# A change to a kernel

A Trainium2 kernel in raw Bass. Each change is traced through the code before it is run; then its result is given, and at the end why.

## The inputs

From the reference program:

~~~python
kernel_name = 'mk_adaln_d1_jaxref_r4_93bb07'
~~~

The reference program's inputs, by name, type and shape:

~~~text
L0_attn_x: float32 [4, 1024, 256]
L0_attn_Wq: float32 [256, 256]
L0_attn_Wk: float32 [256, 256]
L0_attn_Wv: float32 [256, 256]
L0_attn_Wo: float32 [256, 256]
L0_ffn_gate_w: float32 [16, 256]
L0_ffn_w_gate: float32 [16, 256, 128]
L0_ffn_w_up: float32 [16, 256, 128]
L0_ffn_w_down: float32 [16, 128, 256]
L0_ffn_ws_gate: float32 [256, 128]
L0_ffn_ws_up: float32 [256, 128]
L0_ffn_ws_down: float32 [128, 256]
L0_c: float32 [4, 256]
L0_wmod: float32 [256, 1536]
~~~

## The kernel

This version passes the check below. Parts that the changes do not touch are left out, as marked.

~~~python
from contextlib import ExitStack
import concourse.bass as bass
from concourse import mybir
ALU = mybir.AluOpType
ACT = mybir.ActivationFunctionType
AX = mybir.AxisListType
F32 = mybir.dt.float32
BF16 = mybir.dt.bfloat16
I32 = mybir.dt.int32
U32 = mybir.dt.uint32
ds = bass.ds
SP, PE = mybir.EngineType.SP, mybir.EngineType.PE
P = 128
MASKED = -1e30
# ... lines 15 to 21 stand in the diff
    NE, _, M = w_gate.shape
    H, SINKS, WINDOW = 16, 4, 128
    DH = D // H
    SCALE = DH ** -0.5
    TOPK, ROUTE_SCALE = 2, 2.5
    C = D // P
    CH = H // C
    HG = H // 4
    TPB = T // P
    TILES = B * TPB
    GROUP = 4
    GPB = TPB // GROUP
    CAP = B * T // P + 1
# ... lines 35 to 47 stand in the diff
        def sb(name, shape, dt=F32):
            return ctx.enter_context(nc.sbuf_tensor(name, shape, dt))
        def sem(name):
            return ctx.enter_context(nc.semaphore(name))
        slots = nc.dram_tensor("slots", (ROWS, DX), F32, kind="Internal").ap()
        ys = nc.dram_tensor("ys", (TOPK * B * T + NPAD * P, D), F32, kind="Internal").ap()
        mod_rows_out = nc.dram_tensor("mod_rows_out", (B, 4 * D), F32, kind="Internal").ap()
        bank = [ctx.enter_context(nc.psum_tensor(f"bank{i}", [P, 512], F32)) for i in range(8)]
        ident = sb("ident", [P, P])
        ident_b = sb("ident_b", [P, P], BF16)
        before_b = sb("before_b", [P, P], BF16)
        ones_b = sb("ones_b", [P, P], BF16)
# ... lines 60 to 65 left out
        expert_row = sb("expert_row", [P, NE])
# ... lines 67 to 71 left out
        h_flat = h_sb[:].rearrange("p j d -> p (j d)")
# ... lines 73 to 85 left out
        w_gu = sb("w_gu", [P, NE * C * 2 * M])
# ... lines 87 to 92 left out
        wmod_flat = wmod_sb[:].rearrange("p c n -> p (c n)")
        kt_bd = wmod_flat[:, 0:H * P].rearrange("p (c i n) -> p c i n", c=C, i=CH)
        mod_col = sb("mod_col", [P, 2 * C * B])
        GA, SB_, CB, GB = range(4)
# ... lines 97 to 104 left out
        xs = sb("xs", [P, TILES * D])
# ... lines 106 to 146 left out
        sg = sb("sg", [P, UNROLL, M])
        act_sb = sb("act_sb", [P, UNROLL, M])
        act_t = sb("act_t", [P, UNROLL, P])
        logit = sb("logit", [P, TPB, NE])
        top_v = sb("top_v", [P, TPB, 8])
        top_i = sb("top_i", [P, TPB, 8], U32)
        top_if = sb("top_if", [P, GROUP, TOPK])
# ... lines 154 to 160 stand in the diff
        slot_i = sb("slot_i", [P, TOPK, TPB], I32)
        val_all = sb("val_all", [P, TOPK, TILES])
        e_neg = sb("e_neg", [P, TOPK * TILES])
# ... lines 164 to 183 stand in the diff
        xt = p_flat[:, 0:UNROLL * DX].rearrange("p (k d) -> p k d", d=DX)
# ... lines 185 to 194 stand in the diff
        col_ready mod_out mod_in sm_gate_ps sm_gate_sb
        sm_veps sm_rs sm_xnr sm_chain sm_hr sm_proj sm_vps sm_kqr sm_vr sm_log sm_sub sm_exp sm_ptp sm_ptr
        sm_ops sm_or sm_otp sm_otr sm_out sm_done
        at_ch at_xn at_xnt at_h at_q at_k at_v at_qs at_ks at_vs at_log at_sub
        at_exp at_pt at_pts at_o at_on at_ot at_ots at_out at_x
# ... lines 200 to 216 stand in the diff
            return mod_bc[:, ds(b * (4 * D) + kind * D, n * D)]
        class Chain:
            def __init__(self, eng, s, i=0, per=0, at=0):
                self.eng, self.s, self.i, self.per, self.n = eng, s, i, per, at
            def done(self, ins, alone=False):
                ins.then_inc(self.s, 1)
                self.n += 1
                wait = wait_apart if alone else type(self.eng).wait_ge
                wait(self.eng, self.s, self.i * self.per + self.n)
        def wait_apart(eng, s, value):
            eng.wait_ge(s, value)
            if not isinstance(value, int):
                eng.sem_inc(S["waited_apart"], 1)
        def pad_rows(j):
            return pads[:, 2 * j:2 * j + DX]
        def pad_experts(eng, engine, first):
            rows = nc.values_load_multi_w_load_instructions(
                misc[0:1, first:first + NE // 2], (engine,), min_val=0, max_val=ROWS - P,
                skip_runtime_bounds_check_because="a count of at most all tokens, on its expert's first row")[1]
# ... lines 236 to 242 stand in the diff
            return nc.values_load_multi_w_load_instructions(
                tab[0:1, ds(first, n)], (engine,), min_val=0, max_val=top,
                skip_runtime_bounds_check_because="the experts' numbers and tiles are clamped where the table is made")[1]
        block = ctx.enter_context(nc.Block())
        @block.sync
        def _(sp):
# ... lines 249 to 259 left out
            for b in range(B):
                dst = xs[:, b * TPB * D:(b + 1) * TPB * D].rearrange("p (j d) -> p j d", d=D)
                sp.dma_start(dst, x[b].rearrange("(j p) d -> p j d", p=P)).then_inc(ld_x[b], 16)
                if b == 0:
                    sp.dma_start(w_route[:, :, NE:NE + M], chunks(ws_gate)).then_inc(S["ld_ws"], 16)
                    sp.dma_start(w_route[:, :, NE + M:NR], chunks(ws_up)).then_inc(S["ld_ws"], 16)
# ... lines 266 to 269 left out
            for b in range(B):
                sp.dma_start(mod_bc[:, b * 4 * D:(b + 1) * 4 * D],
                             mod_rows_out[b:b + 1, :].to_broadcast([P, 4 * D])).then_inc(S["mod_in"], 16)
            sp.wait_ge(S["sm_done"], 1)
            for b in range(B):
                sp.wait_ge(ld_x[b], 16)
# ... lines 276 to 278 left out
            gu = w_gu[:].rearrange("p (c e m) -> p e c m", c=C, m=2 * M)
            for n, w in enumerate((w_gate, w_up)):
                for c in range(C):
                    sp.dma_start(gu[:, :, c, n * M:(n + 1) * M],
# ... lines 283 to 285 left out
            sp.wait_ge(S["const"], N_CONST)
            for s in range(SPARE):
                r = (NE * CAP + s) * P
                sp.dma_start(slots[r:r + P, :], pad_rows(NE + s)).then_inc(S["pad_dmas"], 16)
            sp.wait_ge(S["tables"], 1)
            pad_experts(sp, SP, 0)
            sp.wait_ge(S["tables"], 2)
            last4, fours = tile_count(sp)
            sp.wait_ge(S["pad_dmas"], 16 * (SPARE + NE))
            for s in scattered:
# ... lines 296 to 301 stand in the diff
                    rows = table(SP, TABLE + t, UNROLL, ROWS - P)
                if n > 0:
# ... lines 304 to 309 stand in the diff
                for k in range(UNROLL):
                    wait_apart(sp, ex_tr_ps[k], n)
                    wait_apart(sp, row_ready[k], n)
                    load(rows[k], k)
# ... lines 314 to 342 stand in the diff
            c.done(pool.memset(ident[:], 0.0))
            c.done(pool.affine_select(out=ident[:], in_=ident[:], pattern=[[-1, P]], compare_op=ALU.not_equal,
                                        fill=1.0, base=0, channel_multiplier=1))
            c.done(pool.memset(minus_half[:], -0.5))
            c.done(pool.memset(head_block[:], 1.0))
            c.done(pool.affine_select(out=head_block[:], in_=head_block[:], pattern=[[-SINKS, H]],
                                      compare_op=ALU.is_ge, fill=0.0, base=0, channel_multiplier=1))
            c.done(pool.affine_select(out=head_block[:], in_=head_block[:], pattern=[[SINKS, H]],
                                      compare_op=ALU.is_ge, fill=0.0, base=SINKS - 1, channel_multiplier=-1))
            c.done(pool.memset(own_rows[:], 1.0))
            c.done(pool.affine_select(out=own_rows[:], in_=own_rows[:], pattern=[[-DH, CH]],
                                      compare_op=ALU.is_ge, fill=0.0, base=0, channel_multiplier=1))
            c.done(pool.affine_select(out=own_rows[:], in_=own_rows[:], pattern=[[DH, CH]],
                                      compare_op=ALU.is_ge, fill=0.0, base=DH - 1, channel_multiplier=-1))
            c.done(pool.tensor_copy(ident_b[:], ident[:]))
            c.done(pool.memset(small_mask_b[:], 0.0))
            c.done(pool.affine_select(out=small_mask_b[:], in_=small_mask_b[:],
                                      pattern=[[-SINKS, B], [0, H], [-1, SINKS]], compare_op=ALU.is_ge,
                                      fill=MASKED, base=0, channel_multiplier=1))
            c.done(pool.affine_select(out=small_mask_b[:], in_=small_mask_b[:],
                                      pattern=[[SINKS, B], [0, H], [0, SINKS]], compare_op=ALU.is_ge,
# ... lines 364 to 368 left out
            c.done(pool.affine_select(out=causal_b[:], in_=causal_b[:], pattern=[[-1, P]], compare_op=ALU.is_ge,
                                      fill=MASKED, base=0, channel_multiplier=1))
            c.done(pool.memset(pick_rows[:], 0.0))
            c.done(pool.affine_select(out=pick_rows[:], in_=pick_rows[:], pattern=[[-1, B], [0, SINKS]],
                                      compare_op=ALU.not_equal, fill=1.0, base=0, channel_multiplier=1))
            c.done(pool.memset(before_b[:], 0.0))
            c.done(pool.affine_select(out=before_b[:], in_=before_b[:], pattern=[[-1, P]], compare_op=ALU.is_ge,
                                      fill=1.0, base=0, channel_multiplier=1))
            c.done(pool.memset(ones_b[:], 1.0))
            c.done(pool.memset(v_aug[:], 1.0))
            c.done(pool.memset(counted_b[:], 0.0))
            c.done(pool.memset(pads[:, 0:D], 0.0))
            c.done(pool.memset(pads[:, D:], -1.0))
            c.done(pool.iota(token2[:], pattern=[[2 * P, TILES]], base=0, channel_multiplier=2,
                             allow_small_or_imprecise_dtypes=True))
            c.done(pool.iota(pads[:, D::2], pattern=[[P, NPAD]], base=TOPK * B * T - 1, channel_multiplier=1,
                             allow_small_or_imprecise_dtypes=True))
            c.done(pool.memset(ones_row[:], 1.0))
            c.done(pool.iota(expert_no[:], pattern=[[1, NE]], base=0, channel_multiplier=0,
# ... lines 388 to 397 stand in the diff
                pool.tensor_tensor(rstd[:, r], veps[:, r], minus_half[:, r], ALU.pow).then_inc(S["ln_rstd"], 1)
            def scatter(j):
                for k in range(TOPK):
# ... lines 401 to 411 left out
            for b in range(B):
                rsqrt(b, 1, NORMED[1])
                if b > 0:
                    pool.wait_ge(S["slots_ready"], b * GPB)
# ... lines 416 to 418 left out
                pool.tensor_tensor(wsd_gated[:], wsd_sb[:], mbc(b, GB), ALU.mult).then_inc(S["wsd_ready"], 1)
                if b > 0:
                    scatter(GROUP + 2)
                    scatter(GROUP + 3)
# ... lines 423 to 425 left out
                pool.wait_ge(S["slots_ready"], b * GPB + 1)
# ... lines 427 to 430 left out
            pool.wait_ge(S["slots_ready"], B * GPB)
            for j in range(GROUP, TPB):
                scatter(j)
            pool.wait_ge(S["tables"], 2)
            last4, fours = tile_count(pool)
# ... lines 436 to 453 stand in the diff
            act.dma_start(wmod_sb[:], w_mod.rearrange("(c p) n -> p c n", p=P)).then_inc(S["ld_wmod"], 16)
            for b in range(B):
# ... lines 456 to 464 left out
            act.activation(sm_p[:], sm_p[:], ACT.Exp, scale=SCALE).then_inc(S["sm_exp"], 1)
# ... lines 466 to 469 left out
            act.wait_ge(S["const"], N_CONST)
# ... lines 471 to 480 left out
            def at_exp(b, g):
                act.wait_ge(S["at_sub"], b * (HG + 1) + g + 1)
                if g == HG:
                    act.activation(p_sink[:], p_sink[:], ACT.Exp, scale=SCALE).then_inc(S["at_exp"], 1)
# ... lines 485 to 497 left out
            def second_keys(b, heads):
                for i in heads:
                    last = act.activation(kt_bd[:, 1, i, :], bank[4][:, 2 * P:3 * P], ACT.Copy,
                                          scale=own_rows[:, i:i + 1])
# ... lines 502 to 553 left out
            act.wait_ge(S["tables"], 1)
            pad_experts(act, mybir.EngineType.Activation, NE // 2)
            act.activation(e_neg[:], val_all[:].rearrange("p k t -> p (k t)"), ACT.Exp, scale=-1.0)\
                .then_inc(S["e_ready"], 1)
            act.activation(silu_first[:], ones_row[0:1, 0:1], ACT.Silu)
            act.wait_ge(S["tables"], 2)
            last4, fours = tile_count(act)
            def ex_h(k, n):
                act.wait_ge(ex_tr_ps[k], n)
                copy(ht[:, k, :, :].rearrange("p c n -> p (c n)"), bank[k % 2][:, 0:D]).then_inc(ex_ht[k], 1)
            def ex_weights(k, e):
                copy(w_now[:, k % 2, :, :], w_gu[:].rearrange("p (c n) -> p c n", c=C)[:, :, ds(e, 2 * M)])\
                    .then_inc(ex_w[k], 1)
# ... lines 567 to 572 stand in the diff
            ex_weights(0, e[0])
            ex_h(0, 1)
            for t in range(SURE):
                k, n = t % UNROLL, t // UNROLL + 1
                if k == UNROLL - 1:
                    e = table(ACTE, t + 1, UNROLL, (NE - 1) * 2 * M)
# ... lines 579 to 584 stand in the diff
                for k in range(UNROLL - 1):
                    ex_weights(k + 1, e[k])
                    ex_h(k + 1, n)
                    ex_s(k, n)
# ... lines 589 to 602 stand in the diff
            def transpose(o, i):
                n = i.shape[0]
                return nc.tensor.transpose(o, i, ident[0:n, 0:n])
# ... lines 606 to 617 left out
            for s in range(2 * C):
                for k in range(C):
                    last = mm(bank[2][:, s * B:(s + 1) * B], wmod_sb[:, k, s * P:(s + 1) * P], cond_t[:, k, :],
# ... lines 621 to 653 left out
            pe.wait_ge(S["const"], N_CONST)
# ... lines 655 to 752 left out
            def gate_up(b, j, first=False):
# ... lines 754 to 757 left out
                for k in range(C):
                    last = mm(bank[1][:, 0:NR], ht[:, (j - 1) % UNROLL, k, :], w_route[:, k, :],
# ... lines 760 to 766 left out
            def down(b, j, first=False):
# ... lines 768 to 770 left out
                if not first or j >= 4:
                    pe.wait_ge(S["y_added"], b * TPB + j - 3)
                if j == 2 or j == GROUP + 2:
                    pe.wait_ge(S["rank_read"], b * GPB + j // GROUP)
                mm(bank[3][:, 0:D], act_t[:, (j - 3) % UNROLL, :], wsd_gated[:], start=True, stop=True)\
# ... lines 776 to 785 stand in the diff
                for i in range(GROUP - 1):
                    last = mm(bank[3][:, D + (i + 1) * NE:D + GROUP * NE], ones_b[:],
                              mask_b[:, i:i + 1, :].to_broadcast([P, GROUP - 1 - i, NE]), start=False,
                              stop=(i == GROUP - 2), skip_group_check=True)
# ... lines 790 to 850 left out
            down(B, 0)
            act_tr(B, 1)
# ... lines 853 to 860 stand in the diff
            def ex_tr(k, n):
                pe.wait_ge(xt_in[k], n * 16)
# ... lines 863 to 865 left out
            def ex_gu(k, n):
                pe.wait_ge(ex_ht[k], n)
                for half in range(2):
                    for c in range(C):
                        last = mm(bank[2 + k % 2][:, half * P:(half + 1) * P],
                                  w_now[:, k % 2, c, half * M:(half + 1) * M],
                                  ht[:, k, c, :], start=(c == 0), stop=(c == C - 1))
                last.then_inc(ex_gu_ps[k], 1)
            def ex_dn(k, e, n):
                pe.wait_ge(ex_act_sb[k], n)
                mm(bank[6 + k % 2][:, 0:D], act_t[:, k, :], w_dn[:, ds(e, D)], start=True, stop=True)\
                    .then_inc(ex_y_ps[k], 1)
            e = table(PE, 0, UNROLL, (NE - 1) * 2 * M)
            ex_tr(0, 1)
# ... lines 880 to 885 stand in the diff
                if k == 0 and t > 0:
                    e = table(PE, t, UNROLL, (NE - 1) * 2 * M)
            with pe.Fori(SURE // UNROLL, fours) as u:
                e = table(PE, u * UNROLL - 1, UNROLL + 1, (NE - 1) * 2 * M)
# ... lines 890 to 894 left out
            e = table(PE, last4 * UNROLL + UNROLL - 1, 1, (NE - 1) * 2 * M)
            ex_dn(UNROLL - 1, e[0], fours)
        @block.vector
        def _(dve):
# ... lines 899 to 901 left out
            def at_norm(b, at):
                at.done(v.bn_stats(at_stats[:], xcols(b * TPB + TPB - 1)), alone=True)
                at.done(v.bn_aggr(at_mv[:], at_stats[:]))
                v.tensor_scalar(at_rs[:, 0:1], at_mv[:, 1:2], EPS, None, ALU.add).then_inc(S["ln_veps"], 1)
            def at_xn(b):
                dve.wait_ge(S["ln_rstd"], norm_no(b, "a"))
                v.tensor_scalar(at_xn_sb[:], xcols(b * TPB + TPB - 1), at_mv[:, 0:1], at_rs[:, 1:2], ALU.subtract,
                                ALU.mult).then_inc(S["at_xn"], 1)
            def at_modulate(b):
                dve.wait_ge(S["at_xnt"], b + 1)
                for k in range(C):
                    v.tensor_scalar(at_ht[:, k, :], bank[7][:, k * P:(k + 1) * P],
                                    mod_col[:, ds(b + (C + k) * B, 1)], mod_col[:, ds(b + k * B, 1)],
                                    ALU.mult, ALU.add).then_inc(S["at_h"], 1)
            def at_keys(b):
                dve.wait_ge(S["at_k"], b + 1)
                v.tensor_tensor(kt_bd[:, 0, :, :], bank[5][:, 0:P].unsqueeze(1).to_broadcast([P, CH, P]),
                                own_rows[:].unsqueeze(2).to_broadcast([P, CH, P]), ALU.mult).then_inc(S["at_ks"], 1)
# ... lines 920 to 922 left out
            def at_less_max(b, g, at):
# ... lines 924 to 927 left out
                v.tensor_scalar(less_max[:, hs], m_all[:, hs], -SCALE, None, ALU.mult).then_inc(S["at_sub"], 1)
# ... lines 929 to 937 left out
            def at_add(b, at):
# ... lines 939 to 941 left out
                v.tensor_tensor(tail, tail, o_g[:], ALU.add).then_inc(S["at_x"], 1)
            def norm_stats(b, n, ln):
                r = range(TPB)[NORMED[n]]
                for j in r:
                    v.bn_stats(st[:, j, :], xcols(b * TPB + j)).then_inc(S["ln_ch"], 1)
# ... lines 947 to 954 left out
            def h_tile(b, j, first):
                dve.wait_ge(S["ln_rstd"], norm_no(b, 0 if j < 2 else 1 if j < TPB - 1 else 2))
                v.scalar_tensor_tensor(centred[:, j % 2, :], xcols(b * TPB + j), mv[:, j, 0:1], mbc(b, CB),
                                       ALU.subtract, ALU.mult).then_inc(S["h_cent"], 1)
                if not first:
                    dve.wait_ge(scattered[j // 2], b * (2 * 16 * TOPK))
                wait_apart(dve, S["h_cent"], b * TPB + j + 1)
                v.scalar_tensor_tensor(h_sb[:, j, 0:D], centred[:, j % 2, :], rstd[:, j:j + 1], mbc(b, SB_),
                                       ALU.mult, ALU.add).then_inc(S["h_ready"], 1)
            def activation(b, j):
                k = (j - 1) % TPB
                dve.wait_ge(S["tanh_ready"], b * TPB + j)
                v.scalar_tensor_tensor(act_sb[:, k % UNROLL, :], sg[:, k % UNROLL, :], 1.0, bank[1][:, NE + M:NR],
                                       ALU.add, ALU.mult).then_inc(S["act_ch"], 1)
                v.tensor_scalar(logit[:, k, :], bank[1][:, 0:NE], SATURATED, None, ALU.min)\
                    .then_inc(S["lg_ready"], 1)
                wait_apart(dve, S["act_ch"], b * TPB + j)
                v.scalar_tensor_tensor(act_sb[:, k % UNROLL, :], bank[1][:, NE:NE + M], 0.5,
                                       act_sb[:, k % UNROLL, :], ALU.mult, ALU.mult).then_inc(S["act_ready"], 1)
                wait_apart(dve, S["lg_ready"], b * TPB + j)
                v.max(top_v[:, k, :], logit[:, k, :]).then_inc(S["top_ch"], 1)
                wait_apart(dve, S["top_ch"], b * (2 * TPB) + 2 * j - 1)
                v.max_index(top_i[:, k, :], top_v[:, k, :], logit[:, k, :]).then_inc(S["top_ch"], 1)
            def add_y(b, j):
                dve.wait_ge(S["y_ps"], b * TPB + j - 2)
                x = xcols(b * TPB + j - 3)
                v.tensor_tensor(x, x, bank[3][:, 0:D], ALU.add).then_inc(S["y_added"], 1)
            def chosen(b, j):
                first = b * TPB + j - GROUP
                g = 1 if j == 0 else 0
                r = slice(g * GROUP, (g + 1) * GROUP)
                rt = Chain(dve, S["rt_ch"], b, GPB * RT_CH, -g * RT_CH)
                dve.wait_ge(S["top_ch"], b * (2 * TPB) + 2 * j)
                v.tensor_copy(val_all[:, :, ds(first, GROUP)], top_v[:, r, 0:TOPK].rearrange("p t k -> p k t"))\
                    .then_inc(S["rt_ch"], 1)
                rt.n += 1
                rt.done(v.tensor_copy(top_if[:], top_i[:, r, 0:TOPK]))
                for n in range(TOPK):
                    rt.done(v.tensor_tensor(hot[:, n, :, :], expert_no[:].unsqueeze(1).to_broadcast([P, GROUP, NE]),
                                            top_if[:, :, n:n + 1].to_broadcast([P, GROUP, NE]), ALU.is_equal))
                for col, src in ((D, token2[:, ds(first, GROUP)]), (D + 1, top_if[:, :, 0])):
                    v.tensor_copy(h_sb[:, r, col], src).then_inc(S["rt_ch"], 1)
                    rt.n += 1
                v.tensor_tensor(mask_b[:], hot[:, 0, :, :], hot[:, 1, :, :], ALU.add).then_inc(S["masks"], 1)
                dve.wait_ge(S["masks"], b * GPB + 1 - g)
                rt.done(v.tensor_reduce(mask_sum[:], mask_b[:].rearrange("p t e -> p e t"), AX.X, ALU.add))
# ... lines 1001 to 1008 stand in the diff
                wait_apart(dve, S["y_ps"], b * TPB + j - 2)
                v.tensor_tensor(place[:], bank[3][:, D:D + GROUP * NE].rearrange("p (t e) -> p t e", e=NE),
                                expert_row[:].unsqueeze(1).to_broadcast([P, GROUP, NE]), ALU.add)\
# ... lines 1012 to 1014 left out
            def placed(b, j, rt):
                g = 1 if j == 1 else 0
                dve.wait_ge(S["rank_read"], b * GPB + 1 - g)
                for n in range(TOPK):
                    rt.done(v.tensor_tensor(at_place[:, n, :, :], place[:], hot[:, n, :, :], ALU.mult))
                rt.done(v.tensor_reduce(slot_f[:], at_place[:], AX.X, ALU.add))
                r = slice(g * GROUP, (g + 1) * GROUP)
# ... lines 1022 to 1026 left out
            v.tensor_scalar(sm_rstd[:, 0:1], sm_mv[:, 1:2], EPS, None, ALU.add).then_inc(S["sm_veps"], 1)
# ... lines 1028 to 1036 left out
            for k in range(C):
                view = bank[0][:, k * 2 * NB:(k + 1) * 2 * NB].rearrange("p (n b i) -> p n b i", n=2, b=B)
                for b in range(B):
                    v.tensor_scalar(sm_h[:, k, :, b, :], view[:, :, b, :],
                                    mod_col[:, (C + k) * B + b:(C + k) * B + b + 1],
                                    mod_col[:, k * B + b:k * B + b + 1], ALU.mult, ALU.add).then_inc(S["sm_hr"], 1)
# ... lines 1043 to 1064 left out
            dve.wait_ge(S["const"], N_CONST)
# ... lines 1066 to 1073 left out
            dve.wait_ge(S["const"], N_CONST)
# ... lines 1075 to 1091 left out
            dve.wait_ge(ld_x[0], 16)
            at, ln = Chain(dve, S["at_ch"]), Chain(dve, S["ln_ch"])
# ... lines 1094 to 1105 left out
            v.tensor_tensor(sm_x1, sm_x1, sm_q, ALU.add).then_inc(S["sm_done"], 1)
            dve.wait_ge(S["mod_in"], 16 * B)
            dve.wait_ge(S["ld_ws"], 48)
            for b in range(B):
# ... lines 1110 to 1115 left out
                if not first:
                    rt = chosen(b, 0)
# ... lines 1118 to 1144 left out
                if b + 1 < B:
                    dve.wait_ge(ld_x[b + 1], 16)
                    at_norm(b + 1, at)
                    norm_stats(b + 1, 0, ln)
                rt = chosen(b, 4)
# ... lines 1150 to 1160 left out
                placed(b, 5, rt)
# ... lines 1162 to 1173 left out
            rt = chosen(B, 0)
            ranked(B, 1, rt)
            placed(B, 1, rt)
# ... lines 1177 to 1215 stand in the diff
                dve.wait_ge(ex_silu[k], n)
                v.tensor_tensor(act_t[:, k, :], bank[2 + k % 2][:, P:2 * P], sg[:, k, :], ALU.mult)\
                    .then_inc(ex_act_sb[k], 1)
            def ex_y(k, n, stored):
                dve.wait_ge(ex_y_ps[k], n)
                if stored is not None:
                    dve.wait_ge(y_out[k], stored * 16)
                v.tensor_copy(y_sb[:, k, :], bank[6 + k % 2][:, 0:D]).then_inc(ex_y_sb[k], 1)
            def rows(t, col, k, n):
# ... lines 1225 to 1236 stand in the diff
                    wait_apart(dve, y_out[k], u * 16)
                    rows(u * UNROLL + k, SURE + k, k, n)
                    ex_y((k - 2) % UNROLL, n if k >= 2 else u, u if k >= 2 else u - 1)
# ... lines 1240 to 1254 stand in the diff
        "L0_ffn_w_up", "L0_ffn_w_down", "L0_ffn_ws_gate", "L0_ffn_ws_up", "L0_ffn_ws_down", "L0_c", "L0_wmod"]
_OUTS = [((4, 1024, 256), "float32")]
def kernel(**inputs):
# ... lines 1258 to 1272 left out
    got = tuple(r.results[0][f"out_{i}_dram"] for i in range(len(_OUTS)))
    return got[0]
~~~

## The check

Each version is built for the chip and then run in the instruction-level simulator with its race detector on. The run must end, and the outputs must be finite and agree with the reference within bounds. A version can fail by a data race, a semaphore race, a deadlock, NaN or inf, wrong values, a read of memory that it has not written, or a refusal by the build. The simulator fills memory that was never written with NaN and refuses most reads of bytes that still belong to an earlier tile.

## Change 1, to the kernel above

~~~diff
--- before.py
+++ after.py
@@ -15,7 +15,6 @@
 EPS = 1e-5
 SATURATED = 16.6355
 UNROLL = 4
-SPARE = 2 * UNROLL
 def bass_adaln_attention_moe(nc, x, wq, wk, wv, wo, gate_w, w_gate, w_up, w_down, ws_gate, ws_up,
                              ws_down, cond, w_mod, out):
     B, T, D = x.shape
@@ -35,13 +34,18 @@
     MAX_TILES = (B * T * TOPK - NE) // P + NE
     MAX_TILES += -MAX_TILES % UNROLL
     MIN_TILES = B * T * TOPK // P
+    SURE = MIN_TILES + UNROLL
+    SPARE = SURE + 2 * UNROLL - MIN_TILES
     TABLE = MAX_TILES + UNROLL
     ROWS = (NE * CAP + SPARE) * P
     NB = B * SINKS
     DA = DH + 1
     DX = D + 2
     NPAD = NE + SPARE
-    SURE = MIN_TILES - UNROLL
+    HALVES = B * GPB
+    SEG = HALVES * NE
+    PER_HALF = GROUP * P * TOPK // P
+    ROUND = 2.0 ** 23
     NR = NE + 2 * M
     assert WINDOW == P and D == 2 * P and M == P and H * SINKS == 64
     with ExitStack() as ctx:
@@ -154,7 +158,7 @@
         hot = sb("hot", [P, TOPK, GROUP, NE])
         mask_b = sb("mask_b", [P, GROUP, NE], BF16)
         mask_sum = sb("mask_sum", [P, NE])
-        counted_b = sb("counted_b", [P, 2, NE], BF16)
+        counted_b = sb("counted_b", [P, HALVES + 1, NE], BF16)
         place = sb("place", [P, GROUP, NE])
         at_place = sb("at_place", [P, TOPK, GROUP, NE])
         slot_f = sb("slot_f", [P, TOPK, GROUP])
@@ -164,20 +168,22 @@
         score = sb("score", [P, TOPK, TILES])
         total = sb("total", [P, TILES])
         w_tok = sb("w_tok", [P, TOPK * TILES])
-        steps_no = sb("steps_no", [P, TABLE])
-        row_no = sb("row_no", [P, CAP - 1])
-        n_e = sb("n_e", [P, NE])
-        over = sb("over", [P, NE, CAP - 1])
-        nt_e = sb("nt_e", [P, NE])
-        ones_row = sb("ones_row", [P, NE])
-        end_e = sb("end_e", [P, NE])
+        tile_no = sb("tile_no", [P, 1])
+        ones_row = sb("ones_row", [P, SEG])
+        seg_step = sb("seg_step", [P, SEG])
         tile_e = sb("tile_e", [P, TABLE])
-        jump = sb("jump", [1, NE])
-        past = wmod_flat[:, 0:TABLE * NE].rearrange("p (t e) -> p t e", e=NE)
-        past_jump = wmod_flat[0:1, TABLE * NE:2 * TABLE * NE].rearrange("p (t e) -> p t e", e=NE)
-        past_rows = sb("past_rows", [1, TABLE])
-        n_over = sb("n_over", [1, MAX_TILES // UNROLL])
-        n_fours = sb("n_fours", [1, 1])
+        table_mem = [wmod_flat[:, n * 2 * P:n * 2 * P + 2 * P] for n in range(6)]
+        seg_c = table_mem[0][:, 0:SEG]
+        seg_k = table_mem[1][:, 0:NE + SEG]
+        seg_n = table_mem[2][:, 0:SEG]
+        seg_end = table_mem[3][:, 0:SEG]
+        seg_at = table_mem[4][:, 0:SEG + 1]
+        seg_sel = table_mem[5].rearrange("p (n s) -> p n s", n=2)
+        seg_jump = table_mem[0][:, SEG:2 * SEG]
+        seg_sum = sb("seg_sum", [P, 2])
+        seg_val = sb("seg_val", [P, 2])
+        seg_diag = sb("seg_diag", [P, 2, P], BF16)
+        n_fours = sb("n_fours", [1, 2])
         silu_first = sb("silu_first", [1, 1])
         tab = sb("tab", [1, 2 * TABLE], I32)
         misc = sb("misc", [1, NE + 1], I32)
@@ -185,10 +191,24 @@
         pt_flat = pt_win[:].rearrange("p h n -> p (h n)")
         y_sb = pt_flat[:, 0:UNROLL * D].rearrange("p (k d) -> p k d", d=D)
         row_i = sb("row_i", [P, SURE + UNROLL], I32)
-        QUAD = 4
-        RING = NE * C * 2 * M // (QUAD * TOPK * D)
-        LAST_QUAD = TILES - QUAD
-        got = w_gu[:].rearrange("p (t n d) -> p t n d", n=TOPK, d=D)
+        PAIR = 2
+        PAIRS = TILES // PAIR
+        AHEAD = 2 * (HALVES - 2)
+        got_mem = [h_flat[:, n * 1024:(n + 1) * 1024] for n in range(2)]
+        got_mem += [wmod_flat[:, n * 1024:(n + 1) * 1024] for n in range(3)] + [pt_flat[:, 1024:2048]]
+        RING = len(got_mem)
+        got_mem = [got_mem[p % RING] for p in range(AHEAD)]
+        got_mem += [w_gu[:, n * 1024:(n + 1) * 1024] for n in range(PAIRS - AHEAD)]
+        got_pair = [m.rearrange("p (t n d) -> p t n d", t=PAIR, n=TOPK) for m in got_mem]
+        LAG = 2 * UNROLL
+        def half_loaded(h):
+            return (h + 1) * PER_HALF + NE
+        def weigh_at(t):
+            d, odd = divmod(t - half_loaded(0) - LAG - 2, 2)
+            return d if d >= 0 and not odd and d < TILES else None
+        def first_bank(d):
+            return bank[4] if d < HEAD else bank[d % 2]
+        HEAD = sum(weigh_at(t) is not None for t in range(SURE))
         names = """
         ld_cond ld_wmod ld_small ld_wqk ld_wv ld_ws ld_exp x_small pad_dmas
         const setup_t cond_ready mod_ps mod_rows mod_ready col_ps
@@ -200,17 +220,20 @@
         ln_ch ln_veps ln_rstd h_cent h_ready wsd_ready
         tr_ps tr_sb gu_ps tanh_ready act_ch act_ready aps_ready act_t_sb y_ps y_added lg_ready top_ch rt_ch masks rank_ps
         rank_read slots_ready
-        cnt_ps tb tables waited_apart e_ready part_ready both_ready gated_ready out_ready saved
+        cnt_ps seg_ready seg_ps tb tables waited_apart e_ready part_ready both_ready gated_ready out_ready saved
         """.split()
         S = {n: sem(n) for n in names}
         ld_x = [sem(f"ld_x{b}") for b in range(B)]
         (xt_in, ex_tr_ps, ex_ht, ex_gu_ps, ex_silu, ex_act_sb, ex_w, ex_y_ps, ex_y_sb, row_ready,
-         y_out, got_in) = [
+         y_out) = [
             [sem(f"{n}{k}") for k in range(UNROLL)] for n in """
             xt_in ex_tr_ps ex_ht ex_gu_ps ex_silu ex_act_sb ex_w ex_y_ps ex_y_sb row_ready
-            y_out got_in""".split()]
+            y_out""".split()]
         scattered = [sem(f"scattered{j}") for j in range(0, TPB, 2)]
-        got_last = ld_x
+        got_in = [sem(f"got_in{r}") for r in range(RING)]
+        got_last = ld_x[0:PAIR]
+        def got(d, n):
+            return got_pair[d // PAIR][:, d % PAIR, n, :]
         def xcols(t):
             return xs[:, ds(t * D, D)]
         def mbc(b, kind, n=1):
@@ -236,7 +259,7 @@
             for j, row in enumerate(rows):
                 eng.dma_start(slots[ds(row, P), :], pad_rows(first + j)).then_inc(S["pad_dmas"], 16)
         def tile_count(eng):
-            last4 = eng.value_load(misc[0:1, NE:NE + 1], min_val=MIN_TILES // UNROLL - 1,
+            last4 = eng.value_load(misc[0:1, NE:NE + 1], min_val=SURE // UNROLL,
                                    max_val=MAX_TILES // UNROLL - 1)
             return last4, eng.snap(last4 + 1)
         def table(engine, first, n, top):
@@ -296,6 +319,18 @@
                 sp.wait_ge(s, 2 * 16 * TOPK * B)
             def load(row, k):
                 sp.dma_start(xt[:, k, :], slots[ds(row, P), :]).then_inc(xt_in[k], 16)
+            def load_rows(p):
+                t = p * PAIR
+                sp.dma_start(got_pair[p], ys[t * TOPK * P:(t + PAIR) * TOPK * P, :]
+                             .rearrange("(t p n) d -> p t n d", t=PAIR, n=TOPK)).then_inc(got_in[p % RING], 16)
+            def save(t, n):
+                sp.wait_ge(S["out_ready"], t + n)
+                b, j = divmod(t, TPB)
+                sp.dma_start(out[b, j * P:(j + n) * P, :].rearrange("(t p) d -> p t d", p=P),
+                             xs[:, t * D:(t + n) * D].rearrange("p (t d) -> p t d", d=D)).then_inc(S["saved"], 16)
+            def half_done(h):
+                for k in range(UNROLL):
+                    sp.wait_ge(y_out[k], half_loaded(h) // UNROLL * 16)
             for t in range(SURE + UNROLL):
                 k, n = t % UNROLL, t // UNROLL
                 if k == 0:
@@ -304,6 +339,18 @@
                     sp.wait_ge(ex_tr_ps[k], n)
                     sp.wait_ge(row_ready[k], n)
                 load(rows[k], k)
+                h, at = divmod(t - half_loaded(0) - LAG, PER_HALF)
+                if 0 <= h < HALVES - 3 and at < 2:
+                    if at == 0:
+                        half_done(h)
+                    load_rows(2 * h + at)
+                h = h - 2
+                if h >= 0 and at == 0:
+                    save(h * GROUP, GROUP)
+            h = HALVES - 3
+            half_done(h)
+            load_rows(2 * h)
+            load_rows(2 * h + 1)
             with sp.Fori(SURE // UNROLL, fours) as u:
                 rows = table(SP, u * UNROLL + TABLE + UNROLL, UNROLL, ROWS - P)
                 n = sp.snap(u + 1)
@@ -314,29 +361,18 @@
             for k in range(UNROLL):
                 wait_apart(sp, y_out[k], fours * 16)
                 wait_apart(sp, xt_in[k], fours * 16 + 16)
-            def load_rows(t, n):
-                at = t % (RING * QUAD)
-                sp.dma_start(got[:, at:at + n, :, :],
-                             ys[t * TOPK * P:(t + n) * TOPK * P, :].rearrange("(t p n) d -> p t n d", t=n, n=TOPK))\
-                    .then_inc(got_in[t // QUAD % RING] if n == QUAD else got_last[t - LAST_QUAD], 16)
-            def save(t, n):
-                sp.wait_ge(S["out_ready"], t + n)
-                b, j = divmod(t, TPB)
-                sp.dma_start(out[b, j * P:(j + n) * P, :].rearrange("(t p) d -> p t d", p=P),
-                             xs[:, t * D:(t + n) * D].rearrange("p (t d) -> p t d", d=D)).then_inc(S["saved"], 16)
-            for q in range(RING):
-                load_rows(q * QUAD, QUAD)
-            for t in range(0, LAST_QUAD, QUAD):
-                save(t, QUAD)
-                ahead = t + RING * QUAD
-                if ahead < LAST_QUAD:
-                    load_rows(ahead, QUAD)
-                elif ahead == LAST_QUAD:
-                    for i in range(QUAD):
-                        load_rows(ahead + i, 1)
-            for t in range(LAST_QUAD, TILES):
+            for p in range(AHEAD, PAIRS - 1):
+                load_rows(p)
+            p = PAIRS - 1
+            for i in range(PAIR):
+                t = p * PAIR + i
+                sp.dma_start(got_pair[p][:, i], ys[t * TOPK * P:(t + 1) * TOPK * P, :]
+                             .rearrange("(p n) d -> p n d", n=TOPK)).then_inc(got_last[i], 16)
+            for t in range(HALVES // 2 * GROUP - GROUP, TILES - GROUP, GROUP):
+                save(t, GROUP)
+            for t in range(TILES - GROUP, TILES):
                 save(t, 1)
-            sp.wait_ge(S["saved"], 16 * (LAST_QUAD // QUAD + QUAD))
+            sp.wait_ge(S["saved"], 16 * (HALVES - 1 + GROUP))
         @block.gpsimd
         def _(pool):
             c = Chain(pool, S["const"])
@@ -388,10 +424,10 @@
                              allow_small_or_imprecise_dtypes=True))
             c.done(pool.iota(expert_row[:], pattern=[[CAP * P, NE]], base=0, channel_multiplier=0,
                              allow_small_or_imprecise_dtypes=True))
-            c.done(pool.iota(steps_no[:], pattern=[[1, TABLE]], base=0, channel_multiplier=0,
+            c.done(pool.iota(tile_no[:], pattern=[[0, 1]], base=0, channel_multiplier=1,
                              allow_small_or_imprecise_dtypes=True))
-            c.done(pool.iota(row_no[:], pattern=[[P, CAP - 1]], base=0, channel_multiplier=0,
-                             allow_small_or_imprecise_dtypes=True))
+            c.done(pool.memset(seg_step[:], 1.0))
+            c.done(pool.memset(seg_step[:, NE - 1:SEG - 1:NE], 1.0 - NE))
             assert c.n == N_CONST
             def rsqrt(b, n, r):
                 pool.wait_ge(S["ln_veps"], norm_no(b, n))
@@ -436,18 +472,22 @@
             def put(t, k):
                 pool.indirect_dma_start(out=ys, out_offset=bass.IndirectOffsetOnAxis(ap=row_i[:, t:t + 1], axis=0),
                                         in_=y_sb[:, k, :], in_offset=None).then_inc(y_out[k], 16)
+            def add_out(d):
+                pool.wait_ge(S["gated_ready"], d + 1)
+                pool.tensor_tensor(xcols(d), xcols(d), got(d, 0), ALU.add).then_inc(S["out_ready"], 1)
             for t in range(SURE):
                 pool.wait_ge(ex_y_sb[t % UNROLL], t // UNROLL + 1)
                 put(t, t % UNROLL)
+                d = weigh_at(t - 2)
+                if d is not None:
+                    add_out(d)
             with pool.Fori(SURE // UNROLL, fours) as u:
                 n = pool.snap(u + 1)
                 for k in range(UNROLL):
                     wait_apart(pool, ex_y_sb[k], n)
                     put(SURE + k, k)
-            for t in range(TILES):
-                pool.wait_ge(S["gated_ready"], t + 1)
-                pool.tensor_tensor(xcols(t), xcols(t), got[:, t % (RING * QUAD), 0, :], ALU.add)\
-                    .then_inc(S["out_ready"], 1)
+            for d in range(sum(weigh_at(t - 2) is not None for t in range(SURE)), TILES):
+                add_out(d)
         @block.scalar
         def _(act):
             copy = lambda o, i: act.activation(o, i, ACT.Copy)
@@ -567,6 +607,16 @@
             def ex_s(k, n):
                 act.wait_ge(ex_gu_ps[k], n)
                 act.activation(sg[:, k, :], bank[2 + k % 2][:, 0:P], ACT.Silu).then_inc(ex_silu[k], 1)
+            def weigh(d):
+                p, i = divmod(d, PAIR)
+                if p < PAIRS - 1:
+                    act.wait_ge(got_in[p % RING], 16 * (p // RING + 1))
+                else:
+                    act.wait_ge(got_last[i], 2 * 16)
+                if d > 0:
+                    act.wait_ge(S["both_ready"], d if d < HEAD else d - 1)
+                act.activation(first_bank(d)[:, 0:D], got(d, 0), ACT.Copy, scale=w_tok[:, d:d + 1])\
+                    .then_inc(S["part_ready"], 1)
             act.wait_ge(S["ld_exp"], 16 * (2 * C + 1))
             ACTE = mybir.EngineType.Activation
             e = table(ACTE, 0, UNROLL, (NE - 1) * 2 * M)
@@ -579,6 +629,9 @@
                 ex_weights((k + 1) % UNROLL, e[(k + 1) % UNROLL])
                 ex_h((k + 1) % UNROLL, n if k < UNROLL - 1 else n + 1)
                 ex_s(k, n)
+                d = weigh_at(t)
+                if d is not None:
+                    weigh(d)
             with act.Fori(SURE // UNROLL, fours) as u:
                 e = table(ACTE, u * UNROLL + 1, UNROLL, (NE - 1) * 2 * M)
                 n = act.snap(u + 1)
@@ -589,14 +642,9 @@
                 ex_weights(0, e[UNROLL - 1])
                 ex_h(0, n + 1)
                 ex_s(UNROLL - 1, n)
-            for t in range(TILES):
-                q, k = t // QUAD, t % (RING * QUAD)
-                if t < LAST_QUAD:
-                    act.wait_ge(got_in[q % RING], 16 * (q // RING + 1))
-                else:
-                    act.wait_ge(got_last[t - LAST_QUAD], 2 * 16)
-                act.activation(got[:, k, 0, :], got[:, k, 0, :], ACT.Copy, scale=w_tok[:, t:t + 1])\
-                    .then_inc(S["part_ready"], 1)
+            wait_apart(act, ex_ht[0], fours + 1)
+            for d in range(HEAD, TILES):
+                weigh(d)
         @block.tensor
         def _(pe):
             mm = nc.tensor.matmul
@@ -776,10 +824,11 @@
                     .then_inc(S["y_ps"], 1)
             def rank(b, j):
                 g = 1 if j == 1 else 0
-                pe.wait_ge(S["masks"], b * GPB + 1 - g)
+                half = b * GPB - g
+                pe.wait_ge(S["masks"], half + 1)
                 pe.wait_ge(S["y_added"], b * TPB + j - 3)
                 o = bank[3][:, D:D + GROUP * NE]
-                mm(o, ones_b[:], counted_b[:, g, :].unsqueeze(1).to_broadcast([P, GROUP, NE]), start=True,
+                mm(o, ones_b[:], counted_b[:, half, :].unsqueeze(1).to_broadcast([P, GROUP, NE]), start=True,
                    stop=False, skip_group_check=True)
                 last = mm(o, before_b[:], mask_b[:].rearrange("p t e -> p (t e)"), start=False, stop=False,
                           skip_group_check=True)
@@ -853,8 +902,12 @@
             rank(B, 1)
             down(B, 1)
             pe.wait_ge(S["rt_ch"], RT_CH * GPB * B - AFTER_COUNTED)
-            mm(bank[0][:, 0:NE], ones_b[:], counted_b[:, 0, :], start=True, stop=True).then_inc(S["cnt_ps"], 1)
+            mm(bank[0][:, 0:SEG], ones_b[:], counted_b[:, 1:, :].rearrange("p l e -> p (l e)"), start=True, stop=True)\
+                .then_inc(S["cnt_ps"], 1)
             down(B, 2)
+            pe.wait_ge(S["seg_ready"], 1)
+            mm(bank[4][:, 0:2 * P], ones_b[:], seg_diag[:].rearrange("p n t -> p (n t)"), start=True, stop=True)\
+                .then_inc(S["seg_ps"], 1)
             pe.wait_ge(S["tables"], 2)
             pe.wait_ge(S["ld_exp"], 16 * (2 * C + 1))
             last4, fours = tile_count(pe)
@@ -880,6 +933,8 @@
             for t in range(SURE):
                 k, n = t % UNROLL, t // UNROLL + 1
                 ex_tr((k + 1) % UNROLL, n if k < UNROLL - 1 else n + 1)
+                if t == 1:
+                    pe.wait_ge(S["y_added"], TILES)
                 ex_gu(k, n)
                 if t >= 1:
                     ex_dn((k - 1) % UNROLL, e[(k - 1) % UNROLL], n if k >= 1 else n - 1)
@@ -1001,8 +1056,9 @@
                 return rt
             def ranked(b, j, rt):
                 g = 1 if j == 1 else 0
+                half = b * GPB - g
                 def count():
-                    rt.done(v.tensor_tensor(counted_b[:, 1 - g, :], counted_b[:, g, :], mask_sum[:], ALU.add))
+                    rt.done(v.tensor_tensor(counted_b[:, half + 1, :], counted_b[:, half, :], mask_sum[:], ALU.add))
                 if b == B:
                     count()
                 dve.wait_ge(S["rank_ps"], b * GPB + 1 - g)
@@ -1177,39 +1233,57 @@
             dve.wait_ge(S["cnt_ps"], 1)
             dve.wait_ge(S["slots_ready"], B * GPB)
             tb = Chain(dve, S["tb"])
-            tb.done(v.tensor_copy(n_e[:], bank[0][:, 0:NE]))
-            v.tensor_tensor(misc[:, 0:NE], n_e[0:1, :], expert_row[0:1, :], ALU.add).then_inc(S["tables"], 1)
+            v.tensor_tensor(misc[:, 0:NE], bank[0][0:1, SEG - NE:SEG], expert_row[0:1, :], ALU.add)\
+                .then_inc(S["tables"], 1)
+            v.memset(seg_k[:, 0:NE], 0.0).then_inc(S["tb"], 1)
+            tb.n += 1
+            tb.done(v.tensor_scalar(seg_c, bank[0][:, 0:SEG], 1.0 / P, (P - 1) / (2.0 * P), ALU.mult, ALU.add))
+            tb.done(v.tensor_scalar(seg_c, seg_c, ROUND, None, ALU.add))
+            tb.done(v.tensor_scalar(seg_k[:, NE:], seg_c, -ROUND, None, ALU.add))
+            tb.done(v.tensor_tensor(seg_n, seg_k[:, NE:], seg_k[:, 0:SEG], ALU.subtract))
+            tb.done(v.tensor_tensor_scan(seg_end, ones_row[:], seg_n, 0.0, ALU.mult, ALU.add))
+            v.tensor_scalar(seg_at[:, SEG:], seg_end[:, SEG - 1:], -1.0, None, ALU.mult).then_inc(S["tb"], 1)
+            tb.n += 1
+            tb.done(v.tensor_tensor(seg_at[:, 0:SEG], seg_k[:, NE:], seg_end, ALU.subtract))
+            v.scalar_tensor_tensor(seg_sel[:, 0, :], seg_end, tile_no[:], seg_step[:], ALU.is_le, ALU.mult)\
+                .then_inc(S["tb"], 1)
+            tb.n += 1
+            tb.done(v.tensor_tensor(seg_jump, seg_at[:, 1:], seg_at[:, 0:SEG], ALU.subtract))
+            tb.done(v.scalar_tensor_tensor(seg_sel[:, 1, :], seg_end, tile_no[:], seg_jump, ALU.is_le, ALU.mult))
+            tb.done(v.tensor_reduce(seg_sum[:], seg_sel, AX.X, ALU.add))
+            v.tensor_copy(seg_val[:, 0:1], seg_sum[:, 0:1]).then_inc(S["tb"], 1)
+            tb.n += 1
+            tb.done(v.scalar_tensor_tensor(seg_val[:, 1:2], seg_sum[:, 1:2], tile_no[:], seg_at[:, 0:1], ALU.add,
+                                           ALU.add))
+            v.tensor_tensor(seg_diag[:], ident[:].unsqueeze(1).to_broadcast([P, 2, P]),
+                            seg_val[:].unsqueeze(2).to_broadcast([P, 2, P]), ALU.mult).then_inc(S["seg_ready"], 1)
+            tb.done(v.tensor_scalar(n_fours[:, 0:1], seg_end[0:1, SEG - 1:], 1.0 / UNROLL, -2.5 / UNROLL, ALU.mult,
+                                    ALU.add))
+            tb.done(v.tensor_scalar(n_fours[:, 1:2], n_fours[:, 0:1], ROUND, None, ALU.add))
+            tb.done(v.tensor_scalar(misc[:, NE:NE + 1], n_fours[:, 1:2], -ROUND, float(SURE // UNROLL), ALU.add,
+                                    ALU.max))
             add_y(B, 1)
-            tb.done(v.tensor_tensor(over[:], n_e[:].unsqueeze(2).to_broadcast([P, NE, CAP - 1]),
-                                    row_no[:].unsqueeze(1).to_broadcast([P, NE, CAP - 1]), ALU.is_gt))
-            tb.done(v.tensor_reduce(nt_e[:], over[:], AX.X, ALU.add))
-            tb.done(v.tensor_tensor_scan(end_e[:], ones_row[:], nt_e[:], 0.0, ALU.mult, ALU.add))
-            tb.done(v.tensor_scalar(jump[:], nt_e[0:1, :], -float(P), float(CAP * P), ALU.mult, ALU.add))
-            tb.done(v.tensor_tensor(past, steps_no[:].unsqueeze(2).to_broadcast([P, TABLE, NE]),
-                                    end_e[:].unsqueeze(1).to_broadcast([P, TABLE, NE]), ALU.is_ge))
-            tb.done(v.tensor_tensor(past_jump, past[0:1, :, :], jump[:].unsqueeze(1).to_broadcast([1, TABLE, NE]),
-                                    ALU.mult))
-            tb.done(v.tensor_reduce(past_rows[:], past_jump, AX.X, ALU.add))
-            tb.done(v.tensor_reduce(tile_e[:], past, AX.X, ALU.add))
-            tb.done(v.tensor_tensor(n_over[:], end_e[0:1, NE - 1:NE].to_broadcast([1, MAX_TILES // UNROLL]),
-                                    steps_no[0:1, 0:MAX_TILES:UNROLL], ALU.is_gt))
-            tb.done(v.tensor_scalar(tile_e[:], tile_e[:], float(NE - 1), None, ALU.min))
-            tb.done(v.tensor_reduce(n_fours[:], n_over[:], AX.X, ALU.add))
-            tb.done(v.tensor_scalar(tab[:, 0:TABLE], tile_e[0:1, :], float(2 * M), None, ALU.mult))
-            tb.done(v.scalar_tensor_tensor(tab[:, TABLE:2 * TABLE], steps_no[0:1, :], float(P), past_rows[:], ALU.mult,
-                                           ALU.add))
+            dve.wait_ge(S["seg_ps"], 1)
+            tb.done(v.tensor_copy(tile_e[:], bank[4][:, 0:TABLE]))
+            v.tensor_scalar(tab[:, 0:TABLE], bank[4][0:1, 0:TABLE], NE - 1.0, 2.0 * M, ALU.min, ALU.mult)\
+                .then_inc(S["tb"], 1)
+            tb.n += 1
+            tb.done(v.scalar_tensor_tensor(seg_n[0:1, 0:TABLE], tile_e[0:1, :], float(CAP),
+                                           bank[4][0:1, P:P + TABLE], ALU.mult, ALU.add))
+            v.tensor_scalar(tab[:, TABLE:2 * TABLE], seg_n[0:1, 0:TABLE], float(P), None, ALU.mult)\
+                .then_inc(S["tables"], 1)
             add_y(B, 2)
-            v.tensor_scalar(misc[:, NE:NE + 1], n_fours[:], -1.0, None, ALU.add).then_inc(S["tables"], 1)
-            dve.wait_ge(S["e_ready"], 1)
-            sc = score[:].rearrange("p k t -> p (k t)")
-            tb.done(v.tensor_scalar(e_neg[:], e_neg[:], 1.0, None, ALU.add))
-            tb.done(v.reciprocal(sc, e_neg[:]))
-            tb.done(v.tensor_tensor(total[:], score[:, 0, :], score[:, 1, :], ALU.add))
-            tb.done(v.tensor_scalar(total[:], total[:], 1e-20, None, ALU.add))
-            tb.done(v.reciprocal(total[:], total[:]))
-            for n in range(TOPK):
-                tb.done(v.scalar_tensor_tensor(w_tok[:, n * TILES:(n + 1) * TILES], score[:, n, :], ROUTE_SCALE,
-                                              total[:], ALU.mult, ALU.mult))
+            def token_weights():
+                dve.wait_ge(S["e_ready"], 1)
+                sc = score[:].rearrange("p k t -> p (k t)")
+                tb.done(v.tensor_scalar(e_neg[:], e_neg[:], 1.0, None, ALU.add))
+                tb.done(v.reciprocal(sc, e_neg[:]))
+                tb.done(v.tensor_tensor(total[:], score[:, 0, :], score[:, 1, :], ALU.add))
+                tb.done(v.tensor_scalar(total[:], total[:], 1e-20, None, ALU.add))
+                tb.done(v.reciprocal(total[:], total[:]))
+                for n in range(TOPK):
+                    tb.done(v.scalar_tensor_tensor(w_tok[:, n * TILES:(n + 1) * TILES], score[:, n, :], ROUTE_SCALE,
+                                                  total[:], ALU.mult, ALU.mult))
             dve.wait_ge(S["tables"], 2)
             last4, fours = tile_count(dve)
             def ex_act(k, n):
@@ -1225,12 +1299,26 @@
                 dve.wait_ge(xt_in[k], n * 16)
                 v.scalar_tensor_tensor(row_i[:, col:col + 1], xt[:, k, D + 1:DX], tile_e[:, ds(t, 1)],
                                        xt[:, k, D:D + 1], ALU.not_equal, ALU.add).then_inc(row_ready[k], 1)
+            def both(d):
+                dve.wait_ge(S["part_ready"], d + 1)
+                v.scalar_tensor_tensor(bank[5][:, d % 2 * D:(d % 2 + 1) * D], got(d, 1), w_tok[:, d + TILES:d + TILES + 1],
+                                       first_bank(d)[:, 0:D], ALU.mult, ALU.add).then_inc(S["both_ready"], 1)
+            def gated(d):
+                dve.wait_ge(S["both_ready"], d + 1)
+                v.tensor_tensor(got(d, 0), bank[5][:, d % 2 * D:(d % 2 + 1) * D], mbc(d // TPB, GB), ALU.mult)\
+                    .then_inc(S["gated_ready"], 1)
             for t in range(SURE):
                 k, n = t % UNROLL, t // UNROLL + 1
                 rows(t, t, k, n)
                 if t >= 2:
                     ex_y((t - 2) % UNROLL, (t - 2) // UNROLL + 1, (t - 2) // UNROLL if t - 2 >= UNROLL else None)
                 ex_act(k, n)
+                if weigh_at(t) is not None:
+                    both(weigh_at(t))
+                if weigh_at(t - 1) is not None:
+                    gated(weigh_at(t - 1))
+                if t == UNROLL:
+                    token_weights()
             with dve.Fori(SURE // UNROLL, fours) as u:
                 n = dve.snap(u + 1)
                 for k in range(UNROLL):
@@ -1240,15 +1328,10 @@
                     ex_act(k, n)
             ex_y(UNROLL - 2, fours, last4)
             ex_y(UNROLL - 1, fours, last4)
-            for t in range(TILES):
-                k = t % (RING * QUAD)
-                dve.wait_ge(S["part_ready"], t + 1)
-                v.scalar_tensor_tensor(got[:, k, 1, :], got[:, k, 1, :], w_tok[:, t + TILES:t + TILES + 1],
-                                       got[:, k, 0, :], ALU.mult, ALU.add).then_inc(S["both_ready"], 1)
-                dve.wait_ge(S["both_ready"], t + 1)
-                v.tensor_tensor(got[:, k, 0, :], got[:, k, 1, :], mbc(t // TPB, GB), ALU.mult)\
-                    .then_inc(S["gated_ready"], 1)
-N_CONST = 31
+            for d in range(HEAD, TILES):
+                both(d)
+                gated(d)
+N_CONST = 32
 RT_CH = 11
 AFTER_COUNTED = 3
 _INS = ["L0_attn_x", "L0_attn_Wq", "L0_attn_Wk", "L0_attn_Wv", "L0_attn_Wo", "L0_ffn_gate_w", "L0_ffn_w_gate",
~~~

### Trace

1. Hunks in order.
   - Constants: SPARE, SURE = MIN_TILES + UNROLL, HALVES, SEG, PER_HALF, ROUND.
   - `counted_b` gains one slice per half. Most of the `seg_*` tables lie in `wmod_flat`.
   - `got_mem` is a ring over `h_flat`, `wmod_flat`, `pt_flat`, then `w_gu`. `got_in` becomes six semaphores; `seg_ready` and `seg_ps` are new.
   - SP: `load_rows`, `save` and `half_done` enter the expert loop.
   - Pool: the constants change and `add_out` enters the loop.
   - ACT: `weigh` writes banks 4, 0 and 1.
   - PE: `rank` indices, a 128-column count, a bank 4 matmul, a `y_added` wait.
   - DVE: new tables, `token_weights`, `both`, `gated`; N_CONST = 32.

2. Numbers. The output shape gives B=4, T=1024, D=256. `seg_sel` splits 256 columns in two, so SEG=128, HALVES=8 and NE=16. MIN_TILES=64, MAX_TILES=80, SURE=68, SPARE=12, TABLE=84, CAP=33, PER_HALF=8. `weigh_at(t)` gives d=(t-34)/2 at even t from 34 to 66, so HEAD=17.

3. Constants count: two iotas go, one iota and two memsets come, 31 to 32. `seg_step[:, 15:127:16]` sets seven entries to -15. The count agrees.

4. `counted_b`: `rank` reads slice `half`, while `count()` writes `half + 1`. At (B,1) half=7, and slice 8 is written before `rt_ch` reaches RT_CH*8-3. Each group makes 11 increments, the last three in `placed`, so that wait covers the count. Slice 0 is memset. Per-partition counts are at most 32, exact in bf16. `bank[0][:, 0:SEG]` is 512 bytes, and its last 16 columns are the totals used for `misc`.

5. Is the ceiling right? count/128 + 127/256: remainder 0 gives q+0.496, remainder 1 gives q+0.504, remainder 127 gives q+1.488. A separate write after adding 2^23 rounds these to q, q+1, q+1. `seg_n`, its scan and `seg_at = k - end` give tile-in-expert = tile + seg_at[s]; the summed jumps telescope. Past the end, seg_sum is 7*0+16=16 and the tile is t-total, the spare area. seg_val stays below 256, so the bf16 `seg_diag` is exact, and the ones matmul puts it on every partition for `tile_e`.

6. Loop count: (total-2.5)/4 rounded gives 15 for 64, 16 for 65, 19 for 79; the max raises it to at least 17. So fours is 18 to 20. With total 64 the loads reach tile 75, spare index 11 of 12, row 539*128 = ROWS-P. `row_i` has 72 columns and column SURE+k ends at 71. Pads: 28 tiles, `pad_dmas` 16*(12+16). All in range.

7. Could the DVE and PE block over the table? DVE: `cnt_ps`, then `seg_ready`, then `add_y(B, 1)`, then `seg_ps`. PE: count, `down(B, 2)` waiting `y_added` 31, then `seg_ready`. `add_y(B, 1)` comes before the DVE's `seg_ps` wait, so both proceed. `tables` reaches 2 after `tab` and after `misc[NE]`, closed by its `tb.done`.

8. `add_y(B, 2)` now follows `tables` 2 and reads bank 3, which `ex_gu(1)` writes. `if t == 1: pe.wait_ge(S["y_added"], TILES)` orders them, and the DVE reaches that add before its loop. Bank 2 at t=0 is not involved.

9. Are half h's rows complete after `half_loaded(h)` tiles? The sum of ceilings is at most 8(h+1)+15, below 8(h+1)+16. Ranks within an expert follow the halves, so these tiles hold every row of halves up to h. `half_done(0)` waits 96 on each `y_out[k]`: tiles 0 to 23. Each `ex_y` waits for the earlier store of its slot, so the counts do not mix. Later puts touch other `ys` rows or pad rows; reads and writes overlap in the tensor, not in rows. How an indirect write's extent is judged is not printed.

10. SP loads: t=32,33 pairs 0,1; 40,41 pairs 2,3; up to 64,65 pairs 8,9; after the loop 10,11. Saves at t=48, 56, 64 cover tiles 0-3, 4-7, 8-11. Ring reuse: pair 6 at t=56 takes pair 0's bytes after `save(0, 4)` at t=48; pair 8 at t=64 follows `save(4, 4)` at t=56; pairs 10 and 11 follow the save at t=64. `out_ready` comes after the ACT, DVE and Pool reads in chain. Final `saved`: 7 saves of four tiles plus 4 single ones, 11 = HALVES-1+GROUP.

11. Can two loads mix on `got_in[0]`? Pairs 0, 6, 12 use it. Pair 12 is issued after SP sees final `y_out`, which needs ACT work inside its Fori, after `weigh(12)` passed value 32 at t=58. Pair 7 is settled by tile 15 at t=64, pair 8 by tile 16 at t=66, before pairs 13 and 14. Fori has at least one trip. Tile 17 repeats a wait already met. `got_last` reaches 32 after `ld_x`'s 16.

12. Ring bytes: `h_flat` was read by scatters, and SP waits all `scattered` first. The `seg_*` tables are dead by `tables` 2. `pt_flat[:, 1024:2048]` lies beside `y_sb`. `w_gu` pairs come after SP's final `y_out` wait, hence after the last `ex_weights`, which precedes the last `ex_s` on ACT's strict FIFO. Some other uses of the bytes of `wmod_flat` are left out.

13. Deadlock in the loop? At t=32 SP waits tile 23 with loads through 32 issued; DVE stalls in `both(0)` only at t=34, having stored up to tile 32. At t=48, `out_ready` 4 needs Pool's step 42, whose put needs DVE t=44; load 48 is already issued. After t=71, half 5 needs tile 63, copied at DVE t=65, with tiles through 15 from pairs up to 7. Pool adds d=0..15 in its loop and 16..31 after. No cycle.

14. PSUM. `weigh(d)` writes bank 4 after `both_ready` d, so `both(d-1)` has read it. From 17 on, banks d%2 wait d-1, covering d-2. PE's last write there is the prefetch into bank 0, read by `ex_h(0, fours + 1)`, awaited through `ex_ht[0]`. Bank 5 is used by the DVE alone, its read-after-write guarded by `both_ready`. The Trainium skill's PSUM page names two engines in one bank and quadrant as a collision; none is found. It also allows one PSUM tensor input per VectorE instruction: `both` and `gated` each have one.

15. `token_weights` runs at DVE t=4; ACT reads `w_tok` only after a load that needed tile 23's `ex_y`, later on the DVE, so the write is ordered. `e_ready` is independent of the loop.

16. Weighing: no certain fault was found. The riskiest access is the early `ys` read beside later scatters, closed row by row by `sp.wait_ge(y_out[k], half_loaded(h) // UNROLL * 16)`. If it fails, a race reported there or an unseen alias is likeliest. The forecast is a pass.

Verdict before the run: it passes the check (chance of passing: 80 in 100).

### Result

The version passed the check.

## Why change 1 passed

A near version failed with a data race:

~~~text
PsumBankConflict: PSUM bank conflict (core 0): PE WRITE(bank3) and the earlier DVE READ(bank3) both use PSUM bank 3, partitions 0-31, and nothing orders them: the earlier instruction is DVE instruction #608 and engine PE is only synchronized with DVE instructions through #607.
Prior Instruction I-6355 : DVE TensorTensor wait:S[y_ps]>=32 out=[dt.float32@xs_set+7936:[[8192, 128], [1, 256]]] in=[dt.float32@xs_set+7936:[[8192, 128], [1, 256]], dt.float32@bank3_set:[[512, 128], [1, 256]]] op=AluOpType.add  update:S[y_added]++1
[cut]
~~~

From that version to this one (the hunks that bear on the fault; 5 others are left out):

~~~diff
--- before.py
+++ after.py
@@ -930,4 +934,6 @@
                 k, n = t % UNROLL, t // UNROLL + 1
                 ex_tr((k + 1) % UNROLL, n if k < UNROLL - 1 else n + 1)
+                if t == 1:
+                    pe.wait_ge(S["y_added"], TILES)
                 ex_gu(k, n)
                 if t >= 1:
~~~

The easiest break is PSUM bank 3. In the kernel before change 1, `add_y(B, 2)` stood before the second `tables` increment on the DVE, so PE's `pe.wait_ge(S["tables"], 2)` also covered its read of bank 3. The change moves the increment to the `tab` write and puts the add after it. PE can then enter its expert loop with the add still open.

`ex_gu(1, 1)` writes `bank[2 + k % 2]`, which is bank 3. The line `if t == 1: pe.wait_ge(S["y_added"], TILES)` closes this: TILES is 32, and the 32nd `y_added` comes from that add.

The near version lacks the line. Its message names I-6355, a DVE add waiting `S[y_ps]>=32` on `xs_set+7936`, that is 31*256, the last tile. It says PE is synchronized only through #607, while the add is #608; #607 is likely the `tables` increment issued just before. The PE write is not named by id and is likely `ex_gu` at t = 1.

The rule is in the message: two engines' accesses to one bank and partitions must be ordered. The Trainium skill's PSUM page says the same of the hardware, by bank and quadrant.

No deadlock follows, because the add needs only `y_ps` 32, from `down(B, 2)`, which PE issues before its loop.

The trace in hindsight. Step 8 decided it: it found the moved add, bank 3 and the `y_added` wait, the exact fault of the near version. Recounted and in agreement: 28 pad tiles, fours 18 to 20, HEAD 17, 11 saves, `half_done(0)` at 96, 11 `rt_ch` increments per group.

Step 14 overstates with "Bank 5 is used by the DVE alone": `at_keys` reads `bank[5][:, 0:P]` after waiting `at_k`, so another engine fills it earlier, likely PE. The sentence holds only for the weighing stage.

Step 9 left open how an indirect write's extent is judged, and step 12 the unseen uses of `wmod_flat`. The pass shows that neither raised a fault in the simulator; it does not show how that extent is judged, and says nothing of the chip. Step 7 leans partly on the left-out lines of `down`.

To carry over. When a change moves a semaphore increment ahead of other work on its engine, list what the old wait also covered, here a PSUM bank read, and find the new wait that orders each such access before the other engine's next write to that bank.
